# A change to a kernel

A Trainium2 kernel in raw Bass. Each change is traced through the code before it is run; then its result is given, and at the end why.

## The inputs

From the reference program:

~~~python
kernel_name = 'mk_macaron_d1_jaxref_r8_828cc2'
~~~

The reference program's inputs, by name, type and shape:

~~~text
L0_attn_x: float32 [2, 1024, 128]
L0_attn_W_q: float32 [128, 128]
L0_attn_W_k: float32 [128, 128]
L0_attn_W_v: float32 [128, 128]
L0_attn_W_o: float32 [128, 128]
L0_ffn_w_gate: float32 [352, 128]
L0_ffn_w_up: float32 [352, 128]
L0_ffn_w_down: float32 [128, 352]
~~~

## The kernel

This version passes the check below. Parts that the changes do not touch are left out, as marked.

~~~python
from contextlib import ExitStack
import numpy as np
import concourse.bass as bass
from concourse import mybir
ALU = mybir.AluOpType
ACT = mybir.ActivationFunctionType
AX = mybir.AxisListType
F32 = mybir.dt.float32
BF16 = mybir.dt.bfloat16
U32 = mybir.dt.uint32
I32 = mybir.dt.int32
P = 128
B, L, D = 2, 1024, 128
NT = L // P
H, DH = 16, 8
F = 352
QB = 16
G = 4
NG = H // G
FP = 88
FJ = 2 * F // FP
FK = [128, 128, F - 256]
QT = NT // 2
QC = QT * P
SLOTS = 2
PAD = 3
NS = 2
HR = 3 * DH
KR = 3 * HR
KS = KR + 3
RT = H * HR // P
LOADS = 5
VG = G * DH
VB = NG * NT * VG
EPS = 1e-5
SM_SCALE = 1.0 / float(np.sqrt(DH))
NORM_LIMIT = 28.0 * 2.0 / SM_SCALE
PRED = float(np.float32(1.0 - 2.0 ** -24))
EXP_BITS = 0x7F800000
HALF_BIT = 0x00400000
class Chain:
    def __init__(self, engine, sem):
        self.engine, self.sem, self.before, self.n = engine, sem, 0, 0
        engine.sem_clear(sem)
    def wait(self, lane=0):
        if self.n:
            self.engine.wait_ge(self.sem, self.before + lane + 1)
    def step(self, lanes, op):
        for k, lane in enumerate(lanes):
            self.wait(k)
            op(lane).then_inc(self.sem, 1)
        self.before, self.n = self.n, self.n + len(lanes)
def program(nc, x, wgu, wd, wqkv, wo, rope, ident, ident16, ones16, out):
    ctx = ExitStack()
    with ctx:
        def sb(name, shape, dt=F32):
            return ctx.enter_context(nc.sbuf_tensor(name, shape, dt))
        def sem(name):
            return ctx.enter_context(nc.semaphore(name))
        parts_dram = nc.dram_tensor("parts_dram", [2, B * H * HR, L], BF16, kind="Internal").ap()
        shift_dram = nc.dram_tensor("shift_dram", [3, B * H, L], BF16, kind="Internal").ap()
        X = sb("X", [P, (PAD + B * NT + 2) * D])
        wgu_sb = sb("wgu_sb", [FP, FJ * D])
        wd_sb = sb("wd_sb", [P, F])
        wguT = sb("wguT", [P, 2 * F])
        wdT = sb("wdT", [P, 3, D])
        wqkv_sb = sb("wqkv_sb", [P, 3 * D])
        wo_sb = sb("wo_sb", [P, D])
        rope_sb = sb("rope_sb", [P, NT * 16])
        id32 = sb("id32", [P, P])
        id16 = sb("id16", [P, P], BF16)
        minus_half = sb("minus_half", [P, 1])
        eps = sb("eps", [P, 1])
        one = sb("one", [P, 1])
        wt0 = sb("wt0", [P, FJ * D])
        wt1 = sb("wt1", [P, FJ * D])
        wscale = sb("wscale", [P, 2, 64])
        stats = sb("stats", [P, NS, 6])
        moments = sb("moments", [P, NS, 2])
        rstd = sb("rstd", [P, NS, 2])
        bscale = sb("bscale", [P, NS, 2, 32])
        xn = sb("xn", [P, NS, D])
        stats2 = sb("stats2", [P, NS, 6])
        moments2 = sb("moments2", [P, NS, 2])
        rstd2 = sb("rstd2", [P, NS, 2])
        xn2 = sb("xn2", [P, NS, D])
        magic_a = sb("magic_a", [P, NS, D])
        bscale_a = sb("bscale_a", [P, NS, 2, D // QB])
        magic = sb("magic", [P, NS, F])
        xT = sb("xT", [P, NS, D])
        xT2 = sb("xT2", [P, NS, D])
        th = sb("th", [P, NS, F])
        hq = sb("hq", [P, NS, F])
        hT = sb("hT", [P, NS, 3, D])
        qk_cos = sb("qk_cos", [P, NS, 2 * D])
        qk_sin = sb("qk_sin", [P, NS, 2 * D])
        rest = sb("rest", [P, NS, 2 * D])
        parts = sb("parts", [P, NS, 2 * NG, 3, DH, G], BF16)
        shift16 = sb("shift16", [P, NS, H], BF16)
        partsT = sb("partsT", [P, B * NT, 2 * RT, P], BF16)
        shiftT = sb("shiftT", [H, B * NT, P], BF16)
        zeros16 = sb("zeros16", [B * H, L], BF16)
        norms = sb("norms", [P, B * NT, 2 * H])
        A_stage = sb("A_stage", [P, NS, D])
        V = sb("V", [P, B * VB])
        Kop = [sb(f"Kop{i}", [KS, G, L], BF16) for i in range(2)]
        Qop = [sb(f"Qop{i}", [KS, G, L], BF16) for i in range(2)]
        Vop = [sb(f"Vop{i}", [P, NT, G, 32]) for i in range(2)]
        prob = sb("prob", [P, 2, G, QC])
        Osb = sb("Osb", [P, 2, QC])
        rden = sb("rden", [P, 2, 4 * G])
        A = sb("A", [P, B * NT * D])
        norm_max = sb("norm_max", [P, B])
        norm_top = sb("norm_top", [1, B])
        by_maximum = sb("by_maximum", [1, B], I32)
        row_max = sb("row_max", [P, G, NT])
        row_max16 = sb("row_max16", [P, 3, G, NT], BF16)
        ps = [ctx.enter_context(nc.psum_tensor(f"ps{i}", [P, 2, 512], F32)) for i in range(4)]
        x_loaded = [sem(f"x_loaded{b}") for b in range(B)]
        w_loaded, const_loaded = sem("w_loaded"), sem("const_loaded")
        w_chain, wq_ready, wT_psum, wT_copied = sem("w_chain"), sem("wq_ready"), sem("wT_psum"), sem("wT_copied")
        consts_set = sem("consts_set")
        a_chain, b_chain, c_chain, d_chain = sem("a_chain"), sem("b_chain"), sem("c_chain"), sem("d_chain")
        xn_ready = sem("xn_ready")
        moments_ready, rstd_chain, rstd_ready = sem("moments_ready"), sem("rstd_chain"), sem("rstd_ready")
        xq_ready, xqT_psum, xqT_ready = sem("xq_ready"), sem("xqT_psum"), sem("xqT_ready")
        g_ready = sem("g_ready")
        u_ready, gu_used = sem("u_ready"), sem("gu_used")
        th_ready, hq_ready, hT_psum = sem("th_ready"), sem("hq_ready"), sem("hT_psum")
        hT_ready, y_ready = sem("hT_ready"), sem("y_ready")
        x_updated = sem("x_updated")
        moments2_ready, rstd2_ready = sem("moments2_ready"), sem("rstd2_ready")
        xn2_ready, xn2T_psum, xn2T_ready = sem("xn2_ready"), sem("xn2T_psum"), sem("xn2T_ready")
        qkv_ready = sem("qkv_ready")
        qk_ready, v_copied = sem("qk_ready"), sem("v_copied")
        split_chain, last_split_chain, parts_ready = sem("split_chain"), sem("last_split_chain"), sem("parts_ready")
        partsT_psum, partsT_ready, parts_stored = sem("partsT_psum"), sem("partsT_ready"), sem("parts_stored")
        ops_loaded, vop_ready = [sem("ops_loaded0"), sem("ops_loaded1")], sem("vop_ready")
        scores_ready, probs_ready, pv_done = sem("scores_ready"), sem("probs_ready"), sem("pv_done")
        o_copied, oT_psum, o_chain, attn_ready = sem("o_copied"), sem("oT_psum"), sem("o_chain"), sem("attn_ready")
        aT_psum, aT_ready, ao_ready = sem("aT_psum"), sem("aT_ready"), sem("ao_ready")
        out_stored = sem("out_stored")
        zeros_ready, rstd2_chain, staged = sem("zeros_ready"), sem("rstd2_chain"), sem("staged")
        squares_ready, norms_ready = sem("squares_ready"), sem("norms_ready")
        norm_max_ready, norm_maxT_psum = sem("norm_max_ready"), sem("norm_maxT_psum")
        norm_top_ready, choice_ready = sem("norm_top_ready"), sem("choice_ready")
        head_loaded = [sem(f"head_loaded{b}") for b in range(B)]
        head_scores = [sem(f"head_scores{b}") for b in range(B)]
        head_maxima = [sem(f"head_maxima{b}") for b in range(B)]
        head_split, head_stored = [sem(f"head_split{b}") for b in range(B)], [sem(f"head_stored{b}") for b in range(B)]
        head_chain = sem("head_chain")
        block = ctx.enter_context(nc.Block())
        def tile(at):
            return bass.ds(at * D, D)
        def place(at):
            return bass.ds((at + (PAD - 1)) * D, D)
        def copy_on(engine, out, in_):
            return engine.copy(out, in_) if engine is nc.scalar else engine.tensor_copy(out, in_)
        def quantise(v, chain, lanes, between=None):
            def blocks(t):
                return t.rearrange("p (b k) -> p b k", k=QB)
            def wide(a):
                return a.unsqueeze(2).to_broadcast([a.shape[0], a.shape[1], QB])
            chain.step(lanes, lambda a: v.tensor_reduce(a[2], blocks(a[0]), AX.X, ALU.max, apply_absolute_value=True))
            chain.step(lanes, lambda a: v.tensor_scalar(a[2], a[2], 1.0 / 6.0, a[6], ALU.mult, ALU.max))
            chain.step(lanes, lambda a: v.reciprocal(a[3], a[2]))
            if between:
                between()
            chain.step(lanes, lambda a: v.tensor_tensor(blocks(a[4]), blocks(a[0]), wide(a[3]), ALU.mult))
            chain.step(lanes, lambda a: v.tensor_scalar(a[5].bitcast(U32), a[4].bitcast(U32), EXP_BITS, HALF_BIT,
                                                        ALU.bitwise_and, ALU.bitwise_or))
            chain.step(lanes, lambda a: v.tensor_scalar(a[5], a[5], 1.5, 2.0 ** 22, ALU.max, ALU.mult))
            chain.step(lanes, lambda a: v.scalar_tensor_tensor(out=a[4], in0=a[4], scalar=PRED, in1=a[5],
                                                               op0=ALU.mult, op1=ALU.add))
            chain.step(lanes, lambda a: v.tensor_tensor(a[4], a[4], a[5], ALU.subtract))
            for k, a in enumerate(lanes):
                chain.wait(k)
                v.tensor_tensor(blocks(a[1]), blocks(a[4]), wide(a[2]), ALU.mult).then_inc(a[7], 1)
        def a_stats(v, at, s, between=None):
            c = Chain(v, a_chain)
            c.step([0], lambda _: v.bn_stats(stats[:, s, :], X[:, place(at)]))
            if between:
                between()
            c.wait()
            v.bn_aggr(moments[:, s, :], stats[:, s, :]).then_inc(moments_ready, 1)
        def a_lane(s):
            return (xn[:, s, :], xn[:, s, :], bscale_a[:, s, 0, :], bscale_a[:, s, 1, :], xn[:, s, :], magic_a[:, s, :],
                    1e-12, xq_ready)
        def b_lane(s):
            n = F // QB
            return (th[:, s, :], hq[:, s, :], bscale[:, s, 0, 0:n], bscale[:, s, 1, 0:n], th[:, s, :], magic[:, s, :],
                    2e-12, hq_ready)
        def a_normalise(v, at, f, s):
            v.wait_ge(rstd_ready, f + 1)
            v.tensor_scalar(xn[:, s, :], X[:, place(at)], moments[:, s, 0:1], rstd[:, s, 1:2],
                            ALU.subtract, ALU.mult).then_inc(xn_ready, 1)
        def a_quantise(v, at, f, s):
            c = Chain(v, a_chain)
            a_normalise(v, at, f, s)
            v.wait_ge(xn_ready, f + 1)
            quantise(v, c, [a_lane(s)])
        def pool_rstd(g, f, s, m, r, stats_ready, chain, ready):
            g.wait_ge(stats_ready, f + 1)
            g.tensor_tensor(r[:, s, 0:1], m[:, s, 1:2], eps[:, :], ALU.add).then_inc(chain, 1)
            g.wait_ge(chain, f + 1)
            g.tensor_tensor(r[:, s, 1:2], r[:, s, 0:1], minus_half[:, :], ALU.pow).then_inc(ready, 1)
        def a_transpose(pe, f, s, bank):
            pe.wait_ge(xq_ready, f + 1)
            pe.transpose(bank[:, 0:P], xn[:, s, :], id32[:, :]).then_inc(xqT_psum, 1)
        def a_copy(e, f, s, bank):
            e.wait_ge(xqT_psum, f + 1)
            copy_on(e, xT[:, s, :], bank[:, 0:P]).then_inc(xqT_ready, 1)
        def a_gate(pe, f, s, bank):
            pe.wait_ge(xqT_ready, f + 1)
            pe.matmul(bank[:, 0:F], xT[:, s, :], wguT[:, 0:F], start=True, stop=True).then_inc(g_ready, 1)
        def a_up(pe, f, s, bank):
            pe.matmul(bank[:, 0:F], xT[:, s, :], wguT[:, F:2 * F], start=True, stop=True).then_inc(u_ready, 1)
        def b_tanh(a, f, s, bank):
            a.wait_ge(g_ready, f + 1)
            a.activation(th[:, s, :], bank[:, 0:F], ACT.Tanh, scale=0.5).then_inc(th_ready, 1)
        def b_products(v, c, f, s, banks):
            v.wait_ge(th_ready, f + 1)
            c.step([0], lambda _: v.scalar_tensor_tensor(out=th[:, s, :], in0=th[:, s, :], scalar=1.0,
                                                         in1=banks[:, 0, 0:F], op0=ALU.add, op1=ALU.mult))
            v.wait_ge(u_ready, f + 1)
            c.wait()
            v.tensor_tensor(th[:, s, :], th[:, s, :], banks[:, 1, 0:F], ALU.mult).then_inc(gu_used, 1)
        def b_quantise(v, f, s, between=None):
            c = Chain(v, a_chain)
            v.wait_ge(gu_used, f + 1)
            quantise(v, c, [b_lane(s)], between)
        def ab_quantise(v, f, s, f2, s2, between=None):
            c = Chain(v, a_chain)
            v.wait_ge(gu_used, f + 1)
            v.wait_ge(xn_ready, f2 + 1)
            quantise(v, c, [b_lane(s), a_lane(s2)], between)
        def b_transpose(pe, f, s, bank):
            pe.wait_ge(hq_ready, f + 1)
            for k, kk in enumerate(FK):
                last = pe.transpose(bank[0:kk, k * P:(k + 1) * P], hq[:, s, k * P:k * P + kk], id32[:, :])
            last.then_inc(hT_psum, 1)
        def b_copy(e, f, s, bank):
            e.wait_ge(hT_psum, f + 1)
            copy_on(e, hT[:, s, 0:2, :], bank[:, 0:2 * P].rearrange("p (k n) -> p k n", k=2)).then_inc(hT_ready, 1)
            copy_on(e, hT[0:FK[2], s, 2, :], bank[0:FK[2], 2 * P:3 * P]).then_inc(hT_ready, 1)
        def b_down(pe, f, s, bank):
            pe.wait_ge(hT_ready, 2 * f + 2)
            for k, kk in enumerate(FK):
                last = pe.matmul(bank[:, 0:D], hT[0:kk, s, k, :], wdT[0:kk, k, :], start=(k == 0), stop=(k == 2))
            last.then_inc(y_ready, 1)
        def b_residual(v, at, f, bank):
            v.wait_ge(y_ready, f + 1)
            return v.scalar_tensor_tensor(out=X[:, place(at)], in0=bank[:, 0:D], scalar=0.25, in1=X[:, place(at)],
                                          op0=ALU.mult, op1=ALU.add)
        def c_normalise(v, at, f, s, bank, between=(None, None)):
            c = Chain(v, c_chain)
            c.step([0], lambda _: b_residual(v, at, f, bank))
            if between[0]:
                between[0]()
            c.step([0], lambda _: v.bn_stats(stats2[:, s, :], X[:, place(at)]))
            if between[1]:
                between[1]()
            c.wait()
            v.bn_aggr(moments2[:, s, :], stats2[:, s, :]).then_inc(moments2_ready, 1)
        def c_apply(v, at, f, s):
            v.wait_ge(rstd2_ready, f + 1)
            v.tensor_scalar(xn2[:, s, :], X[:, place(at)], moments2[:, s, 0:1], rstd2[:, s, 1:2],
                            ALU.subtract, ALU.mult).then_inc(xn2_ready, 1)
        def c_transpose(pe, f, s, bank):
            pe.wait_ge(xn2_ready, f + 1)
            pe.transpose(bank[:, 0:P], xn2[:, s, :], id32[:, :]).then_inc(xn2T_psum, 1)
        def c_copy(e, f, s, bank):
            e.wait_ge(xn2T_psum, f + 1)
            copy_on(e, xT2[:, s, :], bank[:, 0:P]).then_inc(xn2T_ready, 1)
        def c_project(pe, f, s, bank):
            pe.wait_ge(xn2T_ready, f + 1)
            pe.matmul(bank[:, 0:3 * D], xT2[:, s, :], wqkv_sb[:, :], start=True, stop=True).then_inc(qkv_ready, 1)
# ... lines 278 to 283 left out
            def table(k, n):
                return rope_sb[:, bass.ds(t * 16 + k * half, n)].unsqueeze(1).to_broadcast([P, 2 * H, n])
# ... lines 286 to 294 left out
        def d_norms(v, i, f, s):
            v.wait_ge(squares_ready, f + 1)
            v.tensor_reduce(norms[:, bass.ds(i, 1), :].rearrange("p a h -> p (a h)"),
                            qk_sin[:, s, :].rearrange("p (h d) -> p h d", d=DH), AX.X, ALU.add).then_inc(norms_ready, 1)
        def d_squares(g, f, s):
            g.wait_ge(qk_ready, f + 1)
            g.tensor_tensor(qk_sin[:, s, :], qk_cos[:, s, :], qk_cos[:, s, :], ALU.mult).then_inc(squares_ready, 1)
        def d_split(g, i, f, s, between=None, later=None, chain=None):
            def part(k):
                return parts[:, s, :, k, :, :].rearrange("p g d h -> p g h d")
            def wide(t):
                return t[:, s, :].rearrange("p (g h d) -> p g h d", h=G, d=DH)
            c = Chain(g, chain or split_chain)
            c.step([0], lambda _: g.tensor_copy(part(0), wide(qk_cos)))
            if between:
                between()
            c.step([0], lambda _: g.tensor_tensor(wide(rest), wide(qk_cos), part(0), ALU.subtract))
            c.step([0], lambda _: g.tensor_copy(part(1), wide(rest)))
            if later:
                later()
            c.step([0], lambda _: g.tensor_tensor(wide(rest), wide(rest), part(1), ALU.subtract))
            c.wait()
            g.tensor_copy(part(2), wide(rest)).then_inc(parts_ready, 1)
# ... lines 318 to 320 left out
        def d_transpose(pe, f, s, bank):
            pe.wait_ge(parts_ready, 2 * f + 2)
            dst = bank.bitcast(BF16)
            rows = parts[:, s, :, :, :, :].rearrange("p g k d h -> p (g k d h)")
            for k in range(2 * RT):
                pe.transpose(dst[:, k * P:(k + 1) * P], rows[:, k * P:(k + 1) * P], id16[:, :])
            pe.transpose(dst[0:H, 2 * RT * P:(2 * RT + 1) * P], shift16[:, s, :], id16[:, :]).then_inc(partsT_psum, 1)
        def d_copy(a, i, f, bank):
            a.wait_ge(partsT_psum, f + 1)
            src = bank.bitcast(BF16)
            a.copy(partsT[:, bass.ds(i, 1), :, :].rearrange("p o k n -> p (o k) n"),
                   src[:, 0:2 * RT * P].rearrange("p (k n) -> p k n", n=P)).then_inc(partsT_ready, 1)
            a.copy(shiftT[:, bass.ds(i, 1), :].rearrange("p o n -> p (o n)"),
                   src[0:H, 2 * RT * P:(2 * RT + 1) * P]).then_inc(partsT_ready, 1)
        def d_store(sp, b, t, i):
            sp.wait_ge(partsT_ready, 2 * i + 2)
            cols = bass.ds(t * P, P)
            src = partsT[:, bass.ds(i, 1), :, :].rearrange("p o k n -> p (o k) n")
            for qk in range(2):
                dst = parts_dram[qk, bass.ds(b * (H * HR), H * HR), cols].rearrange("(k p) n -> p k n", p=P)
                sp.dma_start(dst, src[:, qk * RT:(qk + 1) * RT, :]).then_inc(parts_stored, 16)
            dst = shift_dram[0, bass.ds(b * H, H), cols]
            sp.dma_start(dst, shiftT[:, bass.ds(i, 1), :].rearrange("p o n -> p (o n)")).then_inc(parts_stored, 16)
        def w_stage(g, i, s):
            g.tensor_copy(A_stage[:, s, :], A[:, tile(i)]).then_inc(staged, 1)
        def w_transpose(pe, i, s, bank):
            pe.wait_ge(staged, i + 1)
            pe.transpose(bank[:, 0:P], A_stage[:, s, :], id32[:, :]).then_inc(aT_psum, 1)
        def w_copy(a, i, s, bank):
            a.wait_ge(aT_psum, i + 1)
            a.copy(xT2[:, s, :], bank[:, 0:P]).then_inc(aT_ready, 1)
        def w_project(pe, i, s, bank):
            pe.wait_ge(aT_ready, i + 1)
            pe.matmul(bank[:, 0:D], xT2[:, s, :], wo_sb[:, :], start=True, stop=True).then_inc(ao_ready, 1)
        def w_residual(v, at, i, s, bank):
            c = Chain(v, a_chain)
            v.wait_ge(ao_ready, i + 1)
            c.step([0], lambda _: v.tensor_tensor(X[:, place(at)], X[:, place(at)], bank[:, 0:D], ALU.add))
            c.step([0], lambda _: v.bn_stats(stats[:, s, :], X[:, place(at)]))
            c.wait()
            v.bn_aggr(moments[:, s, :], stats[:, s, :]).then_inc(moments_ready, 1)
        def over_tiles(engine, step, first, last):
            for t in range(first, 2):
                step(t, t % 2)
            with engine.Fori(0, last // 2 - 1) as r:
                for k in range(2):
                    step(r * 2 + (2 + k), k)
        F2 = B * NT + 1 + PAD
        ATTN_FREE = 2
        UNITS = 2 * NG
        PER_LOOP = NG
        PER_BODY = 6
        HALF_STEPS = 2 * NT * PER_LOOP
        STARTS = [3 + 10 * j for j in range(PER_BODY)]
        STARTS1 = [14 * j for j in range(NT // 2)]
        EARLY = 2 * PER_BODY
        misc = ps[3]
        def last_banks(i):
            return ps[i % 2] if i < B * NT - 2 else ps[2 + i % 2]
        def at_phase(h, phase, starts=STARTS):
            return [j for j, start in enumerate(starts) if start + phase == h]
        @block.sync
        def _(sp):
            def load_x(b):
                sp.dma_start(X[:, (PAD + b * NT) * D:(PAD + (b + 1) * NT) * D],
                             x[b].rearrange("(p t) d -> p (t d)", t=NT)).then_inc(x_loaded[b], 16)
# ... lines 387 to 398 left out
            def load_parts(n, par, sem):
                def rows(qk, r0, count):
                    view = parts_dram[qk, bass.ds(n * (G * HR), G * HR), :]
                    view = view.rearrange("(r h) n -> r (h n)", h=G)[r0:r0 + count]
                    return view.unsqueeze(0).to_broadcast([3, count, G * L])
                sp.dma_start(Kop[par][0:KR, :, :].rearrange("r h n -> r (h n)"), rows(1, 0, HR)).then_inc(sem, 16)
                for j in range(3):
                    dst = Qop[par][j * HR:(j + 1) * HR, :, :].rearrange("r h n -> r (h n)")
                    sp.dma_start(dst, rows(0, j * DH, DH)).then_inc(sem, 16)
            def load_group(n, par, sem):
                load_parts(n, par, sem)
                sp.dma_start(Qop[par][KR:KS, :, :], shift_dram[:, bass.ds(n * G, G), :]).then_inc(sem, 16)
            def head_traffic(b, g):
                sp.wait_ge(head_stored[b], g * 48 + 48)
                load_parts(g + b * NG, 0, head_loaded[b])
                sp.wait_ge(head_split[b], g + 1)
                for k in range(3):
                    dst = shift_dram[k, bass.ds(g * G + b * H, G), :].rearrange("h (t p) -> p h t", p=P)
                    with nc.allow_non_contiguous_dma("the rare way"):
                        sp.dma_start(dst, row_max16[:, k, :, :]).then_inc(head_stored[b], 16)
# ... lines 419 to 467 left out
            def rstd_1(f, s):
                pool_rstd(g, f, s, moments, rstd, moments_ready, rstd_chain, rstd_ready)
            def rstd_2(f, s):
                pool_rstd(g, f, s, moments2, rstd2, moments2_ready, rstd2_chain, rstd2_ready)
# ... lines 472 to 474 left out
            def tile_step(t, k, last=False):
                def between():
                    if not last:
                        rstd_1(t + 3, 1 - k)
                    rstd_2(t, k)
                d_squares(g, t - 1, 1 - k)
                if last:
                    d_split(g, t - 1, t - 1, 1 - k, later=between)
                else:
                    d_split(g, t - 1, t - 1, 1 - k, between)
# ... lines 485 to 487 left out
            def group_v(b, u, k):
                g.wait_ge(pv_done, (u - 1) * NT + SLOTS)
                n = b * NG + k
                src = V[:, n * NT * VG:(n + 1) * NT * VG].rearrange("p (t h d) -> p t h d", t=NT, h=G)
                ones = one[:, 0:1].unsqueeze(2).unsqueeze(3).to_broadcast([P, NT, G, DH])
                g.tensor_tensor(Vop[k % 2][:, :, :, 0:DH], src, ones, ALU.mult).then_inc(vop_ready, 1)
# ... lines 494 to 527 left out
        def _(v):
# ... lines 529 to 548 left out
            def tile_step(t, k, first=False, last=False):
                if last:
                    b_quantise(v, t, k, between=lambda: c_apply(v, t, t - 1, 1 - k))
                else:
                    ab_quantise(v, t, k, t + 2, k, between=None if first else lambda: c_apply(v, t, t - 1, 1 - k))
                if not first:
                    d_rope(v, 0, t - 1, t - 1, 1 - k, ps[2 + (1 - k)][:, 1, :])
# ... lines 556 to 558 left out
                c_normalise(v, t + 1, t, k, ps[k][:, 1, :], between=(
                    None if last else lambda: a_normalise(v, t + 4, t + 3, 1 - k),
                    None if first else lambda: d_norms(v, t - 1, t - 1, 1 - k)))
            tile_step(0, 0, first=True)
            over_tiles(v, tile_step, 1, NT - 2)
# ... lines 564 to 566 left out
            v.wait_ge(xn_ready, NT + 2)
            quantise(v, c, [a_lane(1)], between=lambda: c_apply(v, NT, NT - 1, 1))
            d_rope(v, 0, NT - 1, NT - 1, 1, ps[3][:, 1, :])
            v.wait_ge(partsT_psum, NT - 1)
            v.wait_ge(qk_ready, NT)
            d_split(v, NT - 1, NT - 1, 1, chain=last_split_chain,
                    between=lambda: (d_squares(v, NT - 1, 1), d_norms(v, NT - 1, NT - 1, 1)))
            def first_hidden():
                b_products(v, Chain(v, b_chain), NT, 0, ps[0])
                b_quantise(v, NT, 0)
            def choose_shift(b, bank, between=None):
                v.wait_ge(norms_ready, (b + 1) * NT)
                v.tensor_reduce(norm_max[:, b:b + 1], norms[:, b * NT:(b + 1) * NT, :], AX.XY,
                                ALU.max).then_inc(norm_max_ready, 1)
                if between:
                    between()
                v.wait_ge(norm_maxT_psum, b + 1)
                v.tensor_reduce(norm_top[:, b:b + 1], bank[0:1, 0:P], AX.X, ALU.max).then_inc(norm_top_ready, 1)
                v.wait_ge(norm_top_ready, b + 1)
                v.tensor_scalar(by_maximum[:, b:b + 1], norm_top[:, b:b + 1], NORM_LIMIT, None,
                                ALU.is_gt).then_inc(choice_ready, 1)
                v.wait_ge(choice_ready, b + 1)
                with v.If(v.value_load(by_maximum[0:1, b:b + 1]) > 0):
                    with v.Fori(0, NG) as g:
                        for n in range(G * NT):
                            v.wait_ge(head_scores[b], g * (G * NT) + (n + 1))
                            v.tensor_reduce(row_max[:, n // NT, n % NT:n % NT + 1], ps[n % 2][:, :, :], AX.XY,
                                            ALU.max).then_inc(head_maxima[b], 1)
                        c = Chain(v, head_chain)
                        v.wait_ge(head_maxima[b], g * (G * NT) + G * NT)
                        c.step([0], lambda _: v.tensor_scalar(row_max[:, :, :], row_max[:, :, :], -1.0, None, ALU.mult))
                        for k in range(2):
                            c.step([0], lambda _: v.tensor_copy(row_max16[:, k, :, :], row_max[:, :, :]))
                            c.step([0], lambda _: v.tensor_tensor(row_max[:, :, :], row_max[:, :, :],
                                                                  row_max16[:, k, :, :], ALU.subtract))
                        c.wait()
                        v.tensor_copy(row_max16[:, 2, :, :], row_max[:, :, :]).then_inc(head_split[b], 1)
            choose_shift(0, misc[:, 1, :], between=first_hidden)
            def copy_o(u, qc):
                v.wait_ge(pv_done, u * NT + (SLOTS + NT))
                v.tensor_copy(Osb[:, qc, :], ps[2][:, qc, :]).then_inc(o_copied, 1)
            def divide(b, half, k, u):
                v.wait_ge(oT_psum, u + 1)
                o = ps[2][:, k % 2, :].rearrange("p (t h c) -> p t h c", t=QT, h=G)
                rd = rden[:, k % 2, :].rearrange("p (t h o) -> p t h o", t=QT, o=1)
                v.reciprocal(rd, o[:, :, :, DH:DH + 1]).then_inc(o_chain, 1)
                v.wait_ge(o_chain, u + 1)
                dst = A[:, bass.ds(half * (QT * D) + b * (NT * D), QT * D)].rearrange("p (t c) -> p t c", t=QT)
                dst = dst[:, :, k * VG:(k + 1) * VG].rearrange("p t (h d) -> p t h d", h=G)
                v.tensor_tensor(dst, o[:, :, :, 0:DH], rd.to_broadcast([P, QT, G, DH]),
                                ALU.mult).then_inc(attn_ready, 1)
            with v.Fori(0, 2) as m:
                for h in range(HALF_STEPS):
# ... lines 620 to 622 left out
                    for j in at_phase(h, 1, STARTS1):
                        c_normalise(v, m * PER_LOOP + (j + NT + 1), m * PER_LOOP + (j + NT), j % 2, misc[:, 1, :])
                        a_copy(v, m * PER_LOOP + (j + NT + 1), (j + 1) % 2, misc[:, 0, :])
                        c_apply(v, m * PER_LOOP + (j + NT + 1), m * PER_LOOP + (j + NT), j % 2)
                    for j in at_phase(h, 3, STARTS1):
                        c_copy(v, m * PER_LOOP + (j + NT), j % 2, misc[:, 1, :])
                    for j in at_phase(h, 5, STARTS1):
                        c = m * PER_LOOP + (j + NT)
                        d_rope(v, 1, m * PER_LOOP + j, c, j % 2, misc[:, 1, :])
                        a_stats(v, c + 3, j % 2)
                        d_norms(v, c, c, j % 2)
                        a_normalise(v, c + 3, c + 2, j % 2)
                    for j in at_phase(h, 7, STARTS1):
                        c = m * PER_LOOP + (j + NT)
                        b_products(v, Chain(v, b_chain), c + 1, (j + 1) % 2, misc)
                        ab_quantise(v, c + 1, (j + 1) % 2, c + 2, j % 2)
                    for j in at_phase(h, 14, STARTS1):
                        b_copy(v, m * PER_LOOP + (j + NT + 1), (j + 1) % 2, misc[:, 0, :])
                    if k and h % (2 * NT) == 6:
                        divide(0, m, k - 1, m * PER_LOOP + (k - 1))
                copy_o(m * PER_LOOP + (PER_LOOP - 1), 1)
                divide(0, m, PER_LOOP - 1, m * PER_LOOP + (PER_LOOP - 1))
            choose_shift(1, ps[0][:, 0, :], between=lambda: (
                a_stats(v, -1, 0), a_copy(v, F2 - PAD, 1, misc[:, 0, :])))
            f = F2 - PAD
            a_normalise(v, -1, f + 1, 0)
            b_products(v, Chain(v, b_chain), f, 1, misc)
            ab_quantise(v, f, 1, f + 1, 0)
            a_stats(v, 0, 1)
            with v.Fori(0, 2) as m:
                for h in range(HALF_STEPS):
                    k = h // (2 * NT)
                    u = m * PER_LOOP + (k + UNITS)
                    for j in at_phase(h, 2):
                        b_residual(v, m * PER_BODY + (j - 2), m * PER_BODY + (j - 3 + F2),
                                   misc[:, 1, :]).then_inc(x_updated, 1)
                        a_copy(v, m * PER_BODY + (j - 2 + F2), j % 2, misc[:, 0, :])
                    for j in at_phase(h, 4):
                        b_products(v, Chain(v, b_chain), m * PER_BODY + (j - 2 + F2), j % 2, misc)
                        a_normalise(v, m * PER_BODY + j, m * PER_BODY + (j - 1 + F2), (j + 1) % 2)
                        ab_quantise(v, m * PER_BODY + (j - 2 + F2), j % 2, m * PER_BODY + (j - 1 + F2), (j + 1) % 2)
                    for j in at_phase(h, 10):
                        w_residual(v, m * PER_BODY + (j + 1), m * PER_BODY + j, j % 2, misc[:, 1, :])
                    for j in at_phase(h, 0):
                        b_copy(v, m * PER_BODY + (j - 3 + F2), (j + 1) % 2, misc[:, 0, :])
                    if k and h % (2 * NT) == 4:
                        copy_o(u - 1, (k - 1) % 2)
                    if k and h % (2 * NT) == 8:
                        divide(1, m, k - 1, u - 1)
                copy_o(m * PER_LOOP + (UNITS + PER_LOOP - 1), 1)
                divide(1, m, PER_LOOP - 1, m * PER_LOOP + (UNITS + PER_LOOP - 1))
            def residual(i, banks):
                b_residual(v, i + 1, i + F2, banks[:, 1, :]).then_inc(x_updated, 1)
            i = EARLY - 2
            a_quantise(v, i + 2, F2 + i + 1, 1)
            residual(i - 1, misc)
            b_products(v, Chain(v, b_chain), F2 + i, 0, last_banks(i))
            w_residual(v, i + 3, i + 2, 0, ps[2][:, 1, :])
            a_normalise(v, i + 3, F2 + i + 2, 0)
            for i in range(EARLY - 2, B * NT):
                s = i % 2
                if i + 2 < B * NT:
                    ab_quantise(v, F2 + i, s, F2 + i + 2, s)
                else:
                    b_quantise(v, F2 + i, s)
                if i > B * NT - 4:
                    residual(i - 1, last_banks(i - 1))
                if i + 3 < B * NT:
                    w_residual(v, i + 4, i + 3, 1 - s, ps[2 + (1 - s)][:, 1, :])
                if i + 1 < B * NT:
                    b_products(v, Chain(v, b_chain), F2 + i + 1, 1 - s, last_banks(i + 1))
                if i < B * NT - 4:
                    residual(i, last_banks(i))
                if i + 3 < B * NT:
                    a_normalise(v, i + 4, F2 + i + 3, 1 - s)
            residual(B * NT - 1, last_banks(B * NT - 1))
        @block.scalar
        def _(a):
            a.dma_start(id32[:, :], ident).then_inc(const_loaded, 16)
            a.dma_start(wqkv_sb[:, :], wqkv).then_inc(const_loaded, 16)
            a.dma_start(rope_sb[:, :], rope).then_inc(const_loaded, 16)
            a.dma_start(id16[:, :], ident16).then_inc(const_loaded, 16)
            a.dma_start(wo_sb[:, :], wo).then_inc(const_loaded, 16)
            a.wait_ge(wT_psum, 1)
            for h in range(2):
                a.copy(wguT[:, h * F:(h + 1) * F], ps[0][:, h, 0:F]).then_inc(wT_copied, 1)
            a_copy(a, 0, 0, ps[1][:, 0, :])
            b_tanh(a, 0, 0, ps[0][:, 0, :])
            a.wait_ge(wT_psum, 2)
            a.copy(wdT[:, 0:2, :], ps[3][:, 0, 0:2 * P].rearrange("p (k n) -> p k n", k=2)).then_inc(wT_copied, 1)
            a.copy(wdT[0:FK[2], 2, :], ps[3][0:FK[2], 0, 2 * P:3 * P]).then_inc(wT_copied, 1)
            def tile_step(t, k, missing=0):
                a_copy(a, t + 1, 1 - k, ps[1 - k][:, 0, :])
                if missing < 2:
                    c_copy(a, t - 1, 1 - k, ps[2 + (1 - k)][:, 0, :])
                b_tanh(a, t + 1, 1 - k, ps[1 - k][:, 0, :])
                b_copy(a, t, k, ps[k][:, 0, :])
                if not missing:
                    d_copy(a, t - 2, t - 2, ps[2 + k][:, 0, :])
            tile_step(0, 0, missing=2)
            tile_step(1, 1, missing=1)
            over_tiles(a, tile_step, 2, NT)
            c_copy(a, NT - 1, 1, ps[3][:, 0, :])
            d_copy(a, NT - 2, NT - 2, ps[2][:, 0, :])
            d_copy(a, NT - 1, NT - 1, ps[3][:, 0, :])
            b_copy(a, NT, 0, ps[0][:, 0, :])
            def exps(u0, k, st, pr):
                kk = (k % 2) * NT + st
                a.wait_ge(scores_ready, u0 * (2 * NT) + (k * 2 * NT + 2 * st + pr + 1))
                if pr == 0:
                    a.wait_ge(pv_done, u0 * NT + (k * NT + st + 1))
                a.activation(prob[:, kk % SLOTS, 2 * pr:2 * pr + 2, :], ps[pr][:, :, :], ACT.Exp,
                             scale=SM_SCALE).then_inc(probs_ready, 1)
            a.sem_inc(probs_ready, 2)
            with a.Fori(0, 2) as m:
                for h in range(HALF_STEPS):
                    exps(m * PER_LOOP, h // (2 * NT), h // 2 % NT, h % 2)
                    for j in at_phase(h, 4, STARTS1):
                        b_tanh(a, m * PER_LOOP + (j + NT + 1), (j + 1) % 2, misc[:, 0, :])
                    for j in at_phase(h, 14, STARTS1):
                        d_copy(a, m * PER_LOOP + (j + NT), m * PER_LOOP + (j + NT), misc[:, 1, :])
            b_tanh(a, F2 - PAD, 1, misc[:, 0, :])
            with a.Fori(0, 2) as m:
                for h in range(HALF_STEPS):
                    exps(m * PER_LOOP + UNITS, h // (2 * NT), h // 2 % NT, h % 2)
                    for j in at_phase(h, 2):
                        b_tanh(a, m * PER_BODY + (j - 2 + F2), j % 2, misc[:, 0, :])
                    for j in at_phase(h, 6):
                        w_copy(a, m * PER_BODY + j, j % 2, misc[:, 1, :])
            a_copy(a, F2 + EARLY - 2, 0, ps[0][:, 0, :])
            b_copy(a, F2 + EARLY - 3, 1, misc[:, 0, :])
            b_tanh(a, F2 + EARLY - 2, 0, ps[0][:, 0, :])
            w_copy(a, EARLY, 0, ps[2][:, 0, :])
            for i in range(EARLY - 2, B * NT):
                s = (i + 1) % 2
                if i + 1 < B * NT:
                    a_copy(a, F2 + i + 1, s, last_banks(i + 1)[:, 0, :])
                    b_tanh(a, F2 + i + 1, s, last_banks(i + 1)[:, 0, :])
                if i + 3 < B * NT:
                    w_copy(a, i + 3, s, ps[2 + s][:, 0, :])
                b_copy(a, F2 + i, 1 - s, last_banks(i)[:, 0, :])
        @block.tensor
        def _(pe):
            pe.wait_ge(const_loaded, 16 * 5)
            pe.wait_ge(wq_ready, 1)
            for j in range(FJ):
                last = pe.transpose(ps[0][:, j // 4, (j % 4) * FP:(j % 4 + 1) * FP], wgu_sb[:, j * D:(j + 1) * D],
                                    id32[0:FP, 0:FP])
            last.then_inc(wT_psum, 1)
            a_transpose(pe, 0, 0, ps[1][:, 0, :])
            pe.wait_ge(wT_copied, 2)
            a_gate(pe, 0, 0, ps[0][:, 0, :])
            a_up(pe, 0, 0, ps[0][:, 1, :])
            pe.wait_ge(wq_ready, 2)
            for k, kk in enumerate(FK):
                last = pe.transpose(ps[3][0:kk, 0, k * P:(k + 1) * P], wd_sb[:, k * P:k * P + kk], id32[:, :])
            last.then_inc(wT_psum, 1)
            pe.wait_ge(wT_copied, 4)
            def tile_step(t, k, missing=0):
                ab, ab1, cd, cd1 = ps[k], ps[1 - k], ps[2 + k], ps[2 + (1 - k)]
                a_transpose(pe, t + 1, 1 - k, ab1[:, 0, :])
                a_gate(pe, t + 1, 1 - k, ab1[:, 0, :])
                if missing < 2:
                    c_transpose(pe, t - 1, 1 - k, cd1[:, 0, :])
                    pe.wait_ge(moments2_ready, t)
                a_up(pe, t + 1, 1 - k, ab1[:, 1, :])
                if missing < 2:
                    c_project(pe, t - 1, 1 - k, cd1[:, 1, :])
                b_transpose(pe, t, k, ab[:, 0, :])
                if not missing:
                    d_transpose(pe, t - 2, k, cd[:, 0, :])
                b_down(pe, t, k, ab[:, 1, :])
            tile_step(0, 0, missing=2)
            tile_step(1, 1, missing=1)
            over_tiles(pe, tile_step, 2, NT)
            pe.wait_ge(partsT_ready, 2 * (NT - 2))
            c_transpose(pe, NT - 1, 1, ps[3][:, 0, :])
            c_project(pe, NT - 1, 1, ps[3][:, 1, :])
            d_transpose(pe, NT - 2, 0, ps[2][:, 0, :])
            d_transpose(pe, NT - 1, 1, ps[3][:, 0, :])
            pe.wait_ge(partsT_ready, 2 * NT)
            pe.wait_ge(v_copied, NT)
            def choose_shift(b, bank, between=None):
                pe.wait_ge(norm_max_ready, b + 1)
                pe.transpose(bank[0:1, 0:P], norm_max[:, b:b + 1], id32[:, :]).then_inc(norm_maxT_psum, 1)
                if between:
                    between()
                pe.wait_ge(choice_ready, b + 1)
                with pe.If(pe.value_load(by_maximum[0:1, b:b + 1]) > 0):
                    with pe.Fori(0, NG) as g:
                        pe.wait_ge(head_loaded[b], g * (16 * 4) + 16 * 4)
                        for n in range(G * NT):
                            if n >= 2:
                                pe.wait_ge(head_maxima[b], g * (G * NT) + (n - 1))
                            q0 = n % NT * P
                            for q in range(2):
                                last = pe.matmul(ps[n % 2][:, q, :], Qop[0][0:KR, n // NT, q0:q0 + P],
                                                 Kop[0][0:KR, n // NT, q * QC:(q + 1) * QC], start=True, stop=True)
                            last.then_inc(head_scores[b], 1)
                    pe.wait_ge(head_maxima[b], H * NT)
                    pe.wait_ge(head_loaded[b], 16 * (4 * NG + 2 * LOADS))
            def scores(u0, half, k, st, pr):
                pe.wait_ge(probs_ready, u0 * (2 * NT) + (k * 2 * NT + 2 * st + pr + 1))
                for q in range(2):
                    j = 2 * pr + q
                    last = pe.matmul(ps[pr][:, q, :], Kop[k % 2][:, j, st * P:(st + 1) * P],
                                     Qop[k % 2][:, j, bass.ds(half * QC, QC)], start=True, stop=True)
                last.then_inc(scores_ready, 1)
            def values(b, u0, k, st, pr):
                kk = (k % 2) * NT + st
                if pr == 0 and st == 0:
                    pe.wait_ge(vop_ready, u0 + (k + 1 + b))
                    pe.wait_ge(attn_ready, u0 + (k + ATTN_FREE - 1))
                pe.wait_ge(probs_ready, u0 * (2 * NT) + (k * 2 * NT + 2 * st + pr + 3))
                for j in range(2 * pr, 2 * pr + 2):
                    last = pe.matmul(ps[2][32 * j:32 * j + 32, k % 2, :], Vop[k % 2][:, st, j, :],
                                     prob[:, kk % SLOTS, j, :], start=(st == 0), stop=(st == NT - 1))
                if pr:
                    last.then_inc(pv_done, 1)
            def turn(u, qc):
                pe.wait_ge(o_copied, u + 1)
                for k in range(QT):
                    last = pe.transpose(ps[2][:, qc, k * P:(k + 1) * P], Osb[:, qc, k * P:(k + 1) * P], id32[:, :])
                last.then_inc(oT_psum, 1)
            def attend(b, m, turn_at, beside):
                u0 = m * PER_LOOP + b * UNITS
                for k in range(PER_LOOP):
                    pe.wait_ge(ops_loaded[k % 2], m * (32 * LOADS) + (16 + 16 * LOADS * (4 * b + k // 2 + 1)))
                    for st in range(NT):
                        for pr in range(2):
                            scores(u0, m, k, st, pr)
                            if st:
                                values(b, u0, k, st - 1, pr)
                            elif k:
                                values(b, u0, k - 1, NT - 1, pr)
                            if k and 2 * st + pr == turn_at:
                                turn(u0 + (k - 1), (k - 1) % 2)
                            beside(k, 2 * st + pr)
                for pr in range(2):
                    values(b, u0, PER_LOOP - 1, NT - 1, pr)
                turn(u0 + (PER_LOOP - 1), 1)
            choose_shift(0, misc[:, 1, :], between=lambda: b_transpose(pe, NT, 0, ps[0][:, 0, :]))
            pe.wait_ge(hT_ready, 2 * (NT + 1))
            pe.sem_inc(pv_done, SLOTS)
            pe.sem_inc(attn_ready, ATTN_FREE)
            with pe.Fori(0, 2) as m:
                def before(k, n):
                    h = k * 2 * NT + n
                    b0, b1 = misc[:, 0, :], misc[:, 1, :]
                    for j in at_phase(h, 1, STARTS1):
                        c = m * PER_LOOP + (j + NT)
                        pe.wait_ge(partsT_ready, 2 * c)
                        b_down(pe, c, j % 2, b1)
                        a_transpose(pe, c + 1, (j + 1) % 2, b0)
                    for j in at_phase(h, 3, STARTS1):
                        a_gate(pe, m * PER_LOOP + (j + NT + 1), (j + 1) % 2, b0)
                        c_transpose(pe, m * PER_LOOP + (j + NT), j % 2, b1)
                    for j in at_phase(h, 5, STARTS1):
                        c_project(pe, m * PER_LOOP + (j + NT), j % 2, b1)
                    for j in at_phase(h, 7, STARTS1):
                        pe.wait_ge(v_copied, m * PER_LOOP + (j + NT + 1))
                        a_up(pe, m * PER_LOOP + (j + NT + 1), (j + 1) % 2, b1)
                    for j in at_phase(h, 13, STARTS1):
                        pe.wait_ge(gu_used, m * PER_LOOP + (j + NT + 2))
                        d_transpose(pe, m * PER_LOOP + (j + NT), j % 2, b1)
                    for j in at_phase(h, 14, STARTS1):
                        b_transpose(pe, m * PER_LOOP + (j + NT + 1), (j + 1) % 2, b0)
                attend(0, m, 5, before)
            pe.sem_inc(y_ready, 1)
            def first_after():
                f = F2 - PAD
                a_transpose(pe, f, 1, misc[:, 0, :])
                a_gate(pe, f, 1, misc[:, 0, :])
                pe.wait_ge(partsT_ready, 2 * B * NT)
                a_up(pe, f, 1, misc[:, 1, :])
            choose_shift(1, ps[0][:, 0, :], between=first_after)
            with pe.Fori(0, 2) as m:
                def after(k, n):
                    h = k * 2 * NT + n
                    b0, b1 = misc[:, 0, :], misc[:, 1, :]
                    for j in at_phase(h, 0):
                        b_transpose(pe, m * PER_BODY + (j - 3 + F2), (j + 1) % 2, b0)
                    for j in at_phase(h, 1):
                        pe.wait_ge(moments_ready, m * PER_BODY + (j + F2))
                        b_down(pe, m * PER_BODY + (j - 3 + F2), (j + 1) % 2, b1)
                        a_transpose(pe, m * PER_BODY + (j - 2 + F2), j % 2, b0)
                    for j in at_phase(h, 2):
                        a_gate(pe, m * PER_BODY + (j - 2 + F2), j % 2, b0)
                    for j in at_phase(h, 3):
                        pe.wait_ge(x_updated, m * PER_BODY + (j + 1))
                        a_up(pe, m * PER_BODY + (j - 2 + F2), j % 2, b1)
                    for j in at_phase(h, 6):
                        pe.wait_ge(gu_used, m * PER_BODY + (j - 1 + F2))
                        w_transpose(pe, m * PER_BODY + j, j % 2, b1)
                    for j in at_phase(h, 8):
                        w_project(pe, m * PER_BODY + j, j % 2, b1)
                attend(1, m, 7, after)
            def gate_up(i):
                s, banks = i % 2, last_banks(i)
                a_transpose(pe, i + F2, s, banks[:, 0, :])
                a_gate(pe, i + F2, s, banks[:, 0, :])
                if EARLY <= i < B * NT - 2:
                    pe.wait_ge(x_updated, PAD + i - 1)
                a_up(pe, i + F2, s, banks[:, 1, :])
            def output(i):
                w_transpose(pe, i, i % 2, ps[2 + i % 2][:, 0, :])
                w_project(pe, i, i % 2, ps[2 + i % 2][:, 1, :])
            i = EARLY - 2
            a_transpose(pe, F2 + i, 0, ps[0][:, 0, :])
            b_transpose(pe, F2 + i - 1, 1, misc[:, 0, :])
            a_gate(pe, F2 + i, 0, ps[0][:, 0, :])
            pe.wait_ge(moments_ready, F2 + EARLY)
            b_down(pe, F2 + i - 1, 1, misc[:, 1, :])
            a_up(pe, F2 + i, 0, ps[0][:, 1, :])
            pe.wait_ge(attn_ready, ATTN_FREE + 2 * UNITS)
            output(i + 2)
            for i in range(EARLY - 2, B * NT):
                banks = last_banks(i)
                if i + 1 < B * NT:
                    gate_up(i + 1)
                if i + 3 < B * NT:
                    if i == EARLY - 2:
                        pe.wait_ge(x_updated, PAD + EARLY - 2)
                    output(i + 3)
                b_transpose(pe, i + F2, i % 2, banks[:, 0, :])
                b_down(pe, i + F2, i % 2, banks[:, 1, :])
def kernel(L0_attn_x, L0_attn_W_q, L0_attn_W_k, L0_attn_W_v, L0_attn_W_o, L0_ffn_w_gate, L0_ffn_w_up, L0_ffn_w_down):
    import concourse.bacc as bacc
    from concourse.bass_utils import run_bass_kernel_spmd
    bf16 = mybir.dt.np(BF16)
    halves = np.arange(D).reshape(H, DH // 2, 2).transpose(0, 2, 1).reshape(-1)
    wq, wk = np.asarray(L0_attn_W_q)[halves], np.asarray(L0_attn_W_k)[halves]
    freqs = np.exp(np.float32(-np.log(10000.0)) * np.arange(0, DH, 2, dtype=np.float32) / np.float32(DH))
    angles = (np.arange(L, dtype=np.float32)[:, None] * freqs.astype(np.float32)).astype(np.float64)
    cos, sin = np.cos(angles), np.sin(angles)
    rope = np.concatenate([cos, cos, sin, -sin], axis=1).astype(np.float32).reshape(P, NT * 16)
    arrays = {
        "x": np.asarray(L0_attn_x),
        "wgu": np.concatenate([np.asarray(L0_ffn_w_gate), np.asarray(L0_ffn_w_up)], axis=0),
        "wd": np.asarray(L0_ffn_w_down),
        "wqkv": np.concatenate([wq.T, wk.T, np.asarray(L0_attn_W_v).T], axis=1),
        "wo": np.asarray(L0_attn_W_o).T,
        "rope": rope,
        "ident": np.eye(P, dtype=np.float32),
        "ident16": np.eye(P, dtype=bf16),
        "ones16": np.ones((3, G, L), dtype=bf16),
    }
    arrays = {k: np.ascontiguousarray(a) for k, a in arrays.items()}
    nc = bacc.Bacc("TRN2", target_bir_lowering=False, num_devices=1)
    args = [nc.dram_tensor(k, a.shape, mybir.dt.from_np(a.dtype), kind="ExternalInput").ap() for k, a in arrays.items()]
    out = nc.dram_tensor("out", (B, L, D), F32, kind="ExternalOutput").ap()
    program(nc, *args, out)
    r = run_bass_kernel_spmd(nc, [arrays], core_ids=[0])
    return r.results[0]["out"]
~~~

## The check

Each version is built for the chip and then run in the instruction-level simulator with its race detector on. The run must end, and the outputs must be finite and agree with the reference within bounds. A version can fail by a data race, a semaphore race, a deadlock, NaN or inf, wrong values, a read of memory that it has not written, or a refusal by the build. The simulator fills memory that was never written with NaN and refuses most reads of bytes that still belong to an earlier tile.

## Change 1, to the kernel above

~~~diff
--- before.py
+++ after.py
@@ -34,7 +34,7 @@
 VB = NG * NT * VG
 EPS = 1e-5
 SM_SCALE = 1.0 / float(np.sqrt(DH))
-NORM_LIMIT = 28.0 * 2.0 / SM_SCALE
+NORM_LIMIT = 1.0
 PRED = float(np.float32(1.0 - 2.0 ** -24))
 EXP_BITS = 0x7F800000
 HALF_BIT = 0x00400000
~~~

### Trace

1. The diff has one hunk. `NORM_LIMIT` falls from `28.0 * 2.0 / SM_SCALE` = 56·√8 ≈ 158.4 to 1.0. It is the scalar of the `ALU.is_gt` that writes `by_maximum`, so it touches the `If` bodies that use `Kop[0]`, `Qop[0]`, `ps[0]`, `ps[1]`, `row_max`, `row_max16` and the `head_*` semaphores. No shape or allocation moves.

2. Which way does the branch go? `norms` holds, per token and head, the sum of eight squared q or k components. `norm_top` is the maximum over 1024 tokens and 32 rows. With normalised inputs to the projection, a maximum above 1.0 is very likely for both batches. So `by_maximum` becomes 1, and the rare bodies are expected to run.

3. Are the values still right there? The maxima come from `Qop[0][0:KR]` times `Kop[0][0:KR]` over both 512-column halves, unscaled. They are negated and split three times into `row_max16`. The store uses `"h (t p) -> p h t"`, and `d_store` puts tile t at columns `t * P`; these agree. Subtracting a row maximum leaves softmax unchanged, so the arithmetic of the printed part holds.

4. Do the loop counts meet? One `load_parts` is 1 + 3 DMAs, adding 64. PE waits for 64, 128, 192 and 256 at g = 0..3. For g = 0, n = 2 needs `head_maxima` 1 and n = 31 needs 30; the vector side gives 32 per trip, and its split waits for 32. At g = 3 the wait is 96 + 32 = 128 = `H * NT`. The final PE wait is 16·(16 + 10) = 416, which needs ten further DMAs. The part of SP that calls `head_traffic`, supplies the initial 48 and makes those ten loads is left out.

5. Reuse across trips: can g + 1 overwrite g? SP waits `head_split >= g + 1` before its three stores, and the next trip waits `head_stored >= (g+1)*48 + 48` before reloading. `head_split` follows all maxima, hence all matmuls. `row_max16` is rewritten only after maxima from the new loads. Both reuses are ordered by those waits.

6. PSUM in batch 1: scores go to `ps[0]` and `ps[1]`. The last `values` of the previous half waits `probs_ready` at 66 relative to u0·16 = 0 for m = 0, which is the initial 2 plus 64 exps; m = 1 adds 64. Exps are therefore done. The norm transpose in `ps[0][:, 0, :]` is read before `norm_top_ready`, then `choice_ready`, which PE awaits. Batch 1 closes.

7. PSUM in batch 0: who last touched `ps[0][:, 0, :]`? PE runs `between=lambda: b_transpose(pe, NT, 0, ps[0][:, 0, :])`, incrementing `hT_psum`. Scalar then runs `b_copy(a, NT, 0, ps[0][:, 0, :])`, reading columns 0:384 and incrementing `hT_ready` to 2·9 = 18. PE proceeds to `wait_ge(choice_ready, 1)`, takes the `If`, waits `head_loaded[0] >= 64`, and at n = 0, q = 0 writes all 512 columns of `ps[0][:, 0, :]`.

8. Does anything put the scalar read before that write? `choice_ready` comes from vector, which needed only `norm_maxT_psum`, incremented before the `b_transpose`. The printed producers of `head_loaded` are SP DMAs behind `head_stored`. Scalar's `partsT_ready` increments for tile 7 precede `b_copy(NT)` in its stream, so they say nothing about its completion. The only signal after the copy is `hT_ready`, and PE's `pe.wait_ge(hT_ready, 2 * (NT + 1))` sits after `choose_shift(0, ...)`, outside the branch. With the branch untaken that wait precedes the first score; with it taken it comes too late.

9. Would timing save it? The DMA delay usually lets the copy end first, but that is no order. The Trainium skill's PSUM page says a TensorE write and a ScalarE access to one bank and quadrant must be guarded by a semaphore. The other bank, `ps[0][:, 1, :]`, is safe: `b_products` finished before `hq_ready`, which `b_transpose` awaited. `ps[1]` was drained by tile 7's residual chain.

10. Weighing: values and counts look sound, and the hidden SP and Pool lines might carry an order not visible here. On the printed lines, the newly live matmul into `ps[0]` bank 0 is unordered against scalar's `b_copy`. The forecast is a data race on that bank.

Verdict before the run: it fails with a data race (chance of passing: 42 in 100).

### Result

The version failed with a data race.

~~~text
PsumBankConflict: PSUM bank conflict (core 0): PE WRITE(ps0) and the earlier Activation READ(ps0) both use PSUM bank 0, partitions 0-31, and nothing orders them: the earlier instruction is Activation instruction #69 and engine PE is only synchronized with Activation instructions through #67.
Prior Instruction I-3599 : ACT TensorCopy out=[dt.float32@hT_set+256:[[768, 96], [1, 128]]] in=[dt.float32@ps0_set+256:[[1024, 96], [1, 128]]]  update:S[hT_ready]++1
Current Instruction I-4703 :  PE Matmult wait:S[head_loaded0]>=R[PE_tmp_4700] out=[dt.float32@ps0_set:[[1024, 128], [1, 512]]] in=[dt.bfloat16@Kop0_set:[[4096, 72], [1, 512]], dt.bfloat16@Qop0_set:[[4096, 72], [1, 128]]] start_tensor_calc=True stop_tensor_calc=True tile_size=(128, 128) tile_position=(0, 0) 
~~~

## Trying a fix

Steps 7 and 8 found it: Activation #69 is the second copy of `b_copy(a, NT, 0, ...)`, reading columns 256 to 383 over 96 partitions, while PE knows Activation only through #67. The wait for `hT_ready` at 18 must precede the `If`; `between` holds it on both paths.

~~~diff
--- before.py
+++ after.py
@@ -862,6 +862,6 @@
                     values(b, u0, PER_LOOP - 1, NT - 1, pr)
                 turn(u0 + (PER_LOOP - 1), 1)
-            choose_shift(0, misc[:, 1, :], between=lambda: b_transpose(pe, NT, 0, ps[0][:, 0, :]))
-            pe.wait_ge(hT_ready, 2 * (NT + 1))
+            choose_shift(0, misc[:, 1, :], between=lambda: (
+                b_transpose(pe, NT, 0, ps[0][:, 0, :]), pe.wait_ge(hT_ready, 2 * (NT + 1))))
             pe.sem_inc(pv_done, SLOTS)
             pe.sem_inc(attn_ready, ATTN_FREE)
~~~

The moved wait counts both copies of tile 8, so every matmul in the branch and every later score follows them. It cannot close a cycle: scalar needs only `hT_psum`, already sent by the `b_transpose` before it, and vector finishes `first_hidden` before it needs anything more from PE. No count changes. The remaining risk is the rare path's left-out SP lines, which this first fault may have hidden, and batch 1. Chance of passing: 83 in 100.

The patched version passed the check.

The pass confirms the ordering fault, and that no second fault showed behind it; the patched version was not run on a chip. The patch cures the fault: the same wait now stands before `choice_ready` on both paths. It gives up only the overlap of scalar's copy with PE's `choice_ready` wait, branch test and, where taken, `head_loaded` wait. Just before the `If` would also have served.

## Why change 1 failed

The deciding rule is that within its engine's stream a wait protects only what follows it: the branch body stood before the `hT_ready` wait. In the first kernel the limit was about 158.4, so the branch was likely not taken, and that wait preceded the first `scores`.

The Trainium skill's PSUM page makes it a chip hazard too: the colliding accesses raise an error, and a late read would get the scores. Whether DMA delay hides it on a chip was not run.

The trace in hindsight. Step 8 decided it, and its conclusion held.

One false wording in step 8: "The only signal after the copy is `hT_ready`". `a.sem_inc(probs_ready, 2)` and the `exps` increments of `probs_ready` also follow it in scalar's stream; PE waits on `probs_ready` only in `scores` and `values`, past the branch, so the conclusion stands. The same step's "needed only `norm_maxT_psum`" is too narrow as well: before `choice_ready` the vector stream also waits `norms_ready` and, in its `first_hidden`, `th_ready` and `u_ready`. The one of these that scalar raises, `th_ready`, precedes the copy, so this changes nothing.

The counts 18, 66, 128 and 416 recount correctly. Step 2 estimated that the branch is taken; I-4703 with its `head_loaded0` wait confirms it for batch 0. Steps 4 and 10 left unprinted SP and Pool lines open; the message settles that no order came from them, and the pass of the patched version that the counts did not hang.

To carry over. When a change makes a rarely taken branch run, check all memory that the branch reads or writes for conflicting accesses by other engines that are ordered only by a wait after the branch, since that wait protects what follows the branch but not the branch body.
